# A change to a kernel

A Trainium2 kernel in raw Bass. Each change is traced through the code before it is run; then its result is given, and at the end why.

## The reference

~~~python
import numpy as np
import jax
import jax.numpy as jnp
def _softmax(x, axis=-1):
    return jax.nn.softmax(x, axis=axis)
def _gelu(x):
    return jax.nn.gelu(x, approximate=True)
def _silu(x):
    return jax.nn.silu(x)
def _sigmoid(x):
    return jax.nn.sigmoid(x)
def _layernorm(x, axis=-1, eps=1e-05):
    m = jnp.mean(x, axis=axis, keepdims=True)
    v = jnp.var(x, axis=axis, keepdims=True)
    return (x - m) / jnp.sqrt(v + eps)
def _scatter_add(tgt, idx, src, axis=0):
    return tgt.at[idx].add(src)
def _segment_sum(src, seg, n):
    return jax.ops.segment_sum(src, seg, n)
kernel_name = 'mk_adj_resnorm_d1_adj_r2_e9f370'
def setup_inputs(seed: int=0):
    np.random.seed(seed)
    _w = jnp.asarray
    def _rec_inputs():
        import jax
        import jax.numpy as jnp
        _gk = jax.random.key(seed)
        x = -0.001003 + 1 * jax.random.normal(jax.random.fold_in(_gk, 1), (6144, 128), jnp.float32)
        _a = jax.random.bernoulli(jax.random.fold_in(_gk, 2), 0.000651042, (6144, 6144))
        _a = jnp.logical_or(_a, jnp.swapaxes(_a, -1, -2))
        _a = jnp.logical_or(_a, jnp.eye(6144, dtype=bool))
        adj = _a.astype(jnp.int32)
        return (x, adj)
    x, adj = _rec_inputs()
    def _L0_gnn_setup():
        import jax, jax.numpy as jnp
        import numpy as np
        M = 6144
        N = 6144
        D = 128
        TEMPERATURE = 0.07
        NEG_PAD = jnp.float32(-2 ** 32 + 1)
        key = jax.random.key(seed)
        k1, k2, k3, k4 = jax.random.split(key, 4)
        xx_anchor = jax.random.normal(k1, (M, D), dtype=jnp.float32)
        inp = jax.random.normal(k2, (N, D), dtype=jnp.float32)
        adj = (jax.random.uniform(k3, (M, N)) < 0.002).astype(jnp.int32)
        limit = jnp.sqrt(6.0 / (D + D)).astype(jnp.float32)
        weight = jax.random.uniform(k4, (D, D), minval=-limit, maxval=limit, dtype=jnp.float32)
        return {'xx_anchor': xx_anchor, 'input': inp, 'adj': adj, 'weight': weight}
    _L0_gnn_all = _L0_gnn_setup()
    _L0_gnn_in = {k: v for k, v in _L0_gnn_all.items() if k in ('input', 'weight')}
    del _L0_gnn_all
    return {'x': x, 'adj': adj, 'L0_gnn_input': _L0_gnn_in['input'], 'L0_gnn_weight': _L0_gnn_in['weight']}
def reference(x, adj, L0_gnn_input, L0_gnn_weight):
    import jax
    import jax.numpy as jnp
    def _L0_gnn_ref(xx_anchor, input, adj, weight):
        import jax, jax.numpy as jnp
        import numpy as np
        M = 6144
        N = 6144
        D = 128
        TEMPERATURE = 0.07
        NEG_PAD = jnp.float32(-2 ** 32 + 1)
        anchor_adj = jnp.einsum('md,de,ne->mn', xx_anchor, weight, input)
        scores = jnp.where(adj > 0, anchor_adj, NEG_PAD)
        atten = jax.nn.softmax(scores / TEMPERATURE, axis=1)
        return atten @ input
    x = _layernorm(x + _L0_gnn_ref(x, L0_gnn_input, adj, L0_gnn_weight), axis=-1)
    return x
_drawn_inputs = setup_inputs
def setup_inputs(seed=0):
    import zlib
    import numpy as np
    out = dict(_drawn_inputs(seed))
    spreads = {}
    factors = {}
    for name, (base, spread) in spreads.items():
        noise = np.random.default_rng([zlib.crc32(name.encode()), seed]).standard_normal(out[name].shape)
        drawn = base * np.exp(spread * noise) if base else spread * noise
        out[name] = jnp.asarray(drawn.astype(out[name].dtype))
    for name, factor in factors.items():
        out[name] = (out[name] * factor).astype(out[name].dtype)
    return out
~~~

## The kernel

This version passes the check below.

~~~python
from contextlib import ExitStack
import concourse.bass as bass
from concourse import mybir
P = 128
TEMPERATURE = 0.07
EPS = 1e-5
MASKED = -(2.0**100)
TINY = 2.0**-40
PROB_SHIFT = 2.0**14
EXP_BITS = 0x7F800000
class Steps:
    def __init__(self, eng, sem):
        self.eng, self.sem, self.base, self.n = eng, sem, 0, 0
    def done(self, ins):
        ins.then_inc(self.sem, 1)
        self.n += 1
        self.eng.wait_ge(self.sem, self.base + self.n)
    def enter(self, base):
        self.base, self.n = base, 0
def settle(eng, passed):
    eng.sem_inc(passed, 1)
def wait(eng, sem, value):
    if not isinstance(value, int) or value > 0:
        eng.wait_ge(sem, value)
def build(nc, x, adj, inp, weight, out):
    f32, f16, bf16, i32 = mybir.dt.float32, mybir.dt.float16, mybir.dt.bfloat16, mybir.dt.int32
    ALU, ACT, AX = mybir.AluOpType, mybir.ActivationFunctionType, mybir.AxisListType
    M, D = x.shape
    N = inp.shape[0]
    TILES = 4
    QUARTERS = 4
    CH = 512
    BLOCKS = 12
    QCOLS = N // QUARTERS
    CHUNKS = QCOLS // CH
    GROUPS = M // (TILES * P)
    UNITS = GROUPS * QUARTERS
    NB, MB = N // P, M // P
    assert QCOLS == BLOCKS * P and CHUNKS == 3 and TILES * CHUNKS == BLOCKS and D == P
    LAG = 2
    DVE_TILES, POOL_TILES = (0, 2), (1, 3)
    ctx = ExitStack()
    with ctx:
        def sb(name, shape, dt):
            return ctx.enter_context(nc.sbuf_tensor(name, shape, dt))
        def sem(name):
            return ctx.enter_context(nc.semaphore(name))
        kT = [sb(f"kT_{h}", [P, N], f16) for h in ("high", "low")]
        v = [sb(f"v_{h}", [P, NB, D], f16) for h in ("high", "low")]
        qT = [sb(f"qT_{h}", [P, M], f16) for h in ("high", "low")]
        qg = [sb(f"qg_{h}", [P, TILES * P], f16) for h in ("high", "low")]
        scores = sb("scores", [P, 2, TILES, QCOLS], f32)
        adj_sb = sb("adj_sb", [P, TILES, QCOLS], i32)
        mask = sb("mask", [P, TILES, QCOLS], bf16)
        pT = [sb(f"pT_{h}", [P, 3, CH], f16) for h in ("high", "low")]
        oT = sb("oT", [P, TILES * P], f32)
        acc = sb("acc", [P, TILES, D], f32)
        peak = sb("peak", [P, TILES, 2, 1 + CHUNKS], f32)
        nbias = sb("nbias", [P, TILES], f32)
        shrink = sb("shrink", [P, QUARTERS, TILES], f32)
        sums = sb("sums", [P, QUARTERS, TILES, CHUNKS], f32)
        usum = sb("usum", [P, TILES], f32)
        total = sb("total", [P, TILES], f32)
        rtotal = sb("rtotal", [P, TILES], f32)
        x_res = sb("x_res", [P, TILES, D], f32)
        y = sb("y", [P, TILES, D], f32)
        bn = sb("bn", [P, TILES, 6], f32)
        meanvar = sb("meanvar", [P, TILES, 2], f32)
        rstd = sb("rstd", [P, TILES], f32)
        o_sb = sb("o_sb", [P, TILES, D], f32)
        ident = sb("ident", [P, P], f32)
        w_sb = sb("w_sb", [P, D], f32)
        xT = sb("xT", [P, 2, CH], f32)
        mags = sb("mags", [P, P], f32)
        pow2 = sb("pow2", [P, P], f32)
        wide = sb("wide", [P, 4], f32)
        rec = sb("rec", [P, 3], f32)
        k_scale = sb("k_scale", [P, 1], f32)
        q_scale = sb("q_scale", [P, 1], f32)
        e_scale = sb("e_scale", [P, 1], f32)
        ne_scale = sb("ne_scale", [P, 1], f32)
        o_scale = sb("o_scale", [P, 1], f32)
        half = sb("half", [P, 1], f32)
        S = [ctx.enter_context(nc.psum_tensor(f"S{b}", [P, CH], f32)) for b in range(3)]
        T = [ctx.enter_context(nc.psum_tensor(f"T{b}", [P, CH], f32)) for b in range(3)]
        O = [ctx.enter_context(nc.psum_tensor(f"O{b}", [P, CH], f32)) for b in range(2)]
        v_raw = scores[:, 1].rearrange("p t c -> p (t c)").rearrange("p (b d) -> p b d", d=D)
        x_raw = scores[:, 0].rearrange("p t c -> p (t c)").rearrange("p (b d) -> p b d", d=D)
        v_in, x_in, w_in = sem("v_in"), sem("x_in"), sem("w_in")
        zeroed, ident_ready = sem("zeroed"), sem("ident_ready")
        mags_ready, mags_turned, pow2_ready, pow2_spread, scales_ready = (
            sem("mags_ready"), sem("mags_turned"), sem("pow2_ready"), sem("pow2_spread"), sem("scales_ready"))
        turned, high_set, low_set = sem("turned"), sem("high_set"), sem("low_set")
        xT_ready, q_ready = sem("xT_ready"), sem("q_ready")
        qhigh_set, qlow_set = sem("qhigh_set"), sem("qlow_set")
        v_high, v_low = sem("v_high"), sem("v_low")
        adj_in = [sem(f"adj_in{i}") for i in range(TILES)]
        mask_ready = [sem(f"mask_ready{i}") for i in range(TILES)]
        qg_ready = sem("qg_ready")
        s_ready, s_used, peak_ready, bias_ready = sem("s_ready"), sem("s_used"), sem("peak_ready"), sem("bias_ready")
        exp_done, t_ready, high_ready, low_ready = sem("exp_done"), sem("t_ready"), sem("high_ready"), sem("low_ready")
        pv_done, oT_ready, o_back, merged = sem("pv_done"), sem("oT_ready"), sem("o_back"), sem("merged")
        dve_step, pool_step = sem("dve_step"), sem("pool_step")
        dve_passed, pool_passed = sem("dve_passed"), sem("pool_passed")
        shrunk = sem("shrunk")
        xres_in, stats_ready, out_ready, stored = sem("xres_in"), sem("stats_ready"), sem("out_ready"), sem("stored")
        def exists(U):
            return not isinstance(U, int) or 0 <= U < UNITS
        def periods(eng, period, steps=None, per_group=0):
            for U in (-2, -1, 0):
                period(U, U % QUARTERS, U // QUARTERS)
            at = steps.n if steps else 0
            with eng.Fori(0, GROUPS - 1) as g:
                if steps:
                    steps.enter(g * per_group + at)
                for q in range(1, QUARTERS + 1):
                    period(g * QUARTERS + q, q % QUARTERS, g + q // QUARTERS)
                if steps:
                    assert steps.n == per_group, steps.n
            if steps:
                steps.enter((GROUPS - 1) * per_group + at)
            for U in range(UNITS - 3, UNITS + 1):
                period(U, U % QUARTERS, U // QUARTERS)
        block = ctx.enter_context(nc.Block())
        @block.sync
        def _(sp):
            sp.sem_inc(stored, 1)
            sp.dma_start(v_raw, inp.rearrange("(b p) d -> p b d", p=P)).then_inc(v_in, 16)
            sp.dma_start(w_sb[:], weight).then_inc(w_in, 16)
            sp.dma_start(x_raw, x.rearrange("(b p) d -> p b d", p=P)).then_inc(x_in, 16)
            def load_adj(U, q, g, i):
                rows = adj[bass.ds(g * (TILES * P) + i * P, P), q * QCOLS:(q + 1) * QCOLS]
                sp.dma_start(adj_sb[:, i], rows).then_inc(adj_in[i], 16)
            def load_x(g):
                rows = x[bass.ds(g * (TILES * P), TILES * P), :].rearrange("(t p) d -> p t d", p=P)
                sp.dma_start(x_res[:], rows).then_inc(xres_in, 16)
            for i in range(TILES):
                load_adj(0, 0, 0, i)
            load_x(0)
            def period(U, q, g):
                for ahead, i in ((1, 3), (1, 2), (2, 1), (2, 0)):
                    V = U + ahead
                    if exists(V) and exists(V + 1):
                        wait(sp, mask_ready[i], (V + 1) * (CHUNKS if i in DVE_TILES else 1))
                        vq = (q + ahead + 1) % QUARTERS
                        load_adj(V + 1, vq, g + (q + ahead + 1) // QUARTERS, i)
                if q == 0 and exists(U - 1):
                    sp.wait_ge(out_ready, 1 + TILES * g)
                    rows = out[bass.ds((g - 1) * (TILES * P), TILES * P), :].rearrange("(t p) d -> p t d", p=P)
                    sp.dma_start(rows, o_sb[:]).then_inc(stored, 16)
                    if exists(U):
                        load_x(g)
            periods(sp, period)
            sp.wait_ge(stored, 1 + 16 * GROUPS)
        @block.gpsimd
        def _(pool):
            steps = Steps(pool, pool_step)
            pool.sem_inc(out_ready, 1)
            nc.gpsimd.memset(ident[:], 0.0).then_inc(zeroed, 1)
            pool.wait_ge(zeroed, 1)
            nc.gpsimd.affine_select(out=ident[:], in_=ident[:], compare_op=ALU.not_equal, fill=1.0, base=0,
                                    pattern=[[-1, P]], channel_multiplier=1).then_inc(ident_ready, 1)
            steps.done(nc.gpsimd.memset(half[:], -0.5))
            def copy_q(g, i):
                for h in range(2):
                    last = nc.gpsimd.tensor_copy(qg[h][:, i * P:(i + 1) * P], qT[h][:, bass.ds(g * (TILES * P) + i * P, P)])
                last.then_inc(qg_ready, 1)
            def make_mask(V, i):
                pool.wait_ge(adj_in[i], 16 * (V + 1))
                wait(pool, s_used, BLOCKS * (V - 1) + CHUNKS * (i + 1))
                settle(pool, pool_passed)
                nc.gpsimd.tensor_scalar(mask[:, i], adj_sb[:, i], 0.0, MASKED, ALU.is_le, ALU.mult).then_inc(mask_ready[i], 1)
            def period(U, q, g):
                if q == 3 and exists(U + 1) and exists(U):
                    pool.wait_ge(s_ready, BLOCKS * (U + 1))
                    copy_q(g + 1, 3)
                if exists(U + 1):
                    make_mask(U + 1, 3)
                if exists(U + 2):
                    make_mask(U + 2, 1)
                if q == 2 and exists(U) and exists(U + 2):
                    for i in range(3):
                        pool.wait_ge(s_ready, BLOCKS * (U + 1) + CHUNKS * (i + 1))
                        copy_q(g + 1, i)
                if isinstance(U, int) and U == -2:
                    pool.wait_ge(qhigh_set, M // CH)
                    pool.wait_ge(qlow_set, M // CH)
                    for i in range(TILES):
                        copy_q(0, i)
                if q == 0 and exists(U - 1):
                    for t in range(TILES):
                        pool.wait_ge(stats_ready, TILES * (g - 1) + t + 1)
                        if t == 0:
                            wait(pool, stored, 1 + 16 * (g - 1))
                        settle(pool, pool_passed)
                        r = rstd[:, t:t + 1]
                        steps.done(nc.gpsimd.tensor_scalar(r, meanvar[:, t, 1:2], 1.0, EPS, ALU.mult, ALU.add))
                        steps.done(nc.gpsimd.tensor_tensor(r, r, half[:], ALU.pow))
                        settle(pool, pool_passed)
                        nc.gpsimd.tensor_scalar(o_sb[:, t], y[:, t], meanvar[:, t, 0:1], r,
                                                ALU.subtract, ALU.mult).then_inc(out_ready, 1)
            periods(pool, period, steps, 2 * TILES)
        @block.tensor
        def _(pe):
            def product_of_x(b):
                pe.wait_ge(xT_ready, b + 1)
                if b >= 2:
                    pe.wait_ge(qlow_set, b - 1)
                nc.tensor.matmul(S[b % 2][:], w_sb[:], xT[:, b % 2], start=True, stop=True).then_inc(q_ready, 1)
            pe.sem_inc(o_back, 1)
            pe.wait_ge(ident_ready, 1)
            pe.wait_ge(mags_ready, 1)
            nc.tensor.transpose(S[0][:, 0:P], mags[:], ident[:]).then_inc(mags_turned, 1)
            pe.wait_ge(pow2_ready, 1)
            nc.tensor.matmul(S[1][:, 0:4], pow2[:], ident[:, 0:4], start=True, stop=True).then_inc(pow2_spread, 1)
            for b in range(2 * (N // CH)):
                if b == 0:
                    pe.wait_ge(v_in, 16)
                if b >= N // CH + 3:
                    pe.wait_ge(xT_ready, b - 2 - N // CH)
                elif b >= 3:
                    pe.wait_ge(low_set, b - 2)
                if b == N // CH:
                    pe.wait_ge(x_in, 16)
                    pe.wait_ge(w_in, 16)
                raw = v_raw if b < N // CH else x_raw
                for j in range(CH // P):
                    last = nc.tensor.transpose(T[b % 3][:, j * P:(j + 1) * P], raw[:, (b * CH // P + j) % NB, :], ident[:])
                last.then_inc(turned, 1)
                if b > N // CH:
                    product_of_x(b - N // CH - 1)
            product_of_x(N // CH - 1)
            def scores_of(U, q, k):
                V, vq = U + 1, (q + 1) % QUARTERS
                i, c = divmod(k, CHUNKS)
                wait(pe, s_used, BLOCKS * V + k - 2)
                if vq == 0 and c == 0:
                    pe.wait_ge(qg_ready, V + i + 1)
                cols = slice(vq * QCOLS + c * CH, vq * QCOLS + (c + 1) * CH)
                rows = slice(i * P, (i + 1) * P)
                bank = S[k % 3]
                nc.tensor.matmul(bank[:], qg[0][:, rows], kT[0][:, cols], start=True, stop=False)
                nc.tensor.matmul(bank[:], qg[0][:, rows], kT[1][:, cols], start=False, stop=False)
                nc.tensor.matmul(bank[:], qg[1][:, rows], kT[0][:, cols], start=False, stop=True).then_inc(s_ready, 1)
            def turn(U, q, k):
                c = k // 4
                if k % 4 == 0:
                    pe.wait_ge(exp_done, BLOCKS * U + CHUNKS * (TILES - 1) + c + 1)
                wait(pe, low_ready, BLOCKS * U + k - 2)
                for i in range(TILES):
                    last = nc.tensor.transpose(T[k % 3][:, i * P:(i + 1) * P], scores[:, q % 2, i, k * P:(k + 1) * P], ident[:])
                last.then_inc(t_ready, 1)
            def product(U, q, j):
                pe.wait_ge(low_ready, BLOCKS * U + j + 1)
                if j == 0:
                    wait(pe, merged, 1 + TILES * (U - 1))
                    if isinstance(U, int) and U == 0:
                        pe.wait_ge(v_high, 1)
                        pe.wait_ge(v_low, 1)
                n = q * BLOCKS + j
                a = dict(start=(j == 0), stop=False)
                nc.tensor.matmul(O[q % 2][:], v[0][:, n, :], pT[0][:, j % 3], **a)
                nc.tensor.matmul(O[q % 2][:], v[0][:, n, :], pT[1][:, j % 3], start=False, stop=False)
                nc.tensor.matmul(O[q % 2][:], v[1][:, n, :], pT[0][:, j % 3], start=False,
                                 stop=(j == BLOCKS - 1)).then_inc(pv_done, 1)
            def turn_back(U, q):
                pe.wait_ge(oT_ready, U + 1)
                for i in range(TILES):
                    last = nc.tensor.transpose(O[q % 2][:, i * P:(i + 1) * P], oT[:, i * P:(i + 1) * P], ident[:])
                last.then_inc(o_back, 1)
            def period(U, q, g):
                for k in range(BLOCKS):
                    if exists(U + 1):
                        scores_of(U, q, k)
                    if k == 0:
                        if exists(U - 1):
                            product(U - 1, (q - 1) % QUARTERS, BLOCKS - LAG)
                        if exists(U):
                            turn(U, q, k)
                        continue
                    if exists(U):
                        turn(U, q, k)
                    if k >= LAG:
                        if exists(U):
                            product(U, q, k - LAG)
                    elif exists(U - 1):
                        product(U - 1, (q - 1) % QUARTERS, BLOCKS + k - LAG)
                    if k == 3 and exists(U - 1):
                        turn_back(U - 1, (q - 1) % QUARTERS)
            periods(pe, period)
        @block.scalar
        def _(act):
            act.wait_ge(scales_ready, 1)
            for b in range(N // CH):
                act.wait_ge(turned, b + 1)
                nc.scalar.activation(kT[0][:, b * CH:(b + 1) * CH], T[b % 3][:], ACT.Copy, scale=k_scale[:]).then_inc(high_set, 1)
            for b in range(M // CH + 1):
                if b < M // CH:
                    act.wait_ge(turned, N // CH + b + 1)
                    if b >= 2:
                        act.wait_ge(q_ready, b - 1)
                    nc.scalar.copy(xT[:, b % 2], T[b % 3][:]).then_inc(xT_ready, 1)
                if b >= 1:
                    act.wait_ge(q_ready, b)
                    nc.scalar.activation(qT[0][:, (b - 1) * CH:b * CH], S[(b - 1) % 2][:], ACT.Copy,
                                         scale=q_scale[:]).then_inc(qhigh_set, 1)
            nc.scalar.activation(v[0][:], v_raw, ACT.Copy, scale=k_scale[:]).then_inc(v_high, 1)
            def exponentials(V, vq, i, c):
                if c == 0:
                    act.wait_ge(bias_ready, TILES * V + i + 1)
                    if vq:
                        nc.scalar.activation(shrink[:, vq, i:i + 1], peak[:, i, vq % 2, 0:1], ACT.Exp,
                                             bias=nbias[:, i:i + 1], scale=e_scale[:]).then_inc(shrunk, 1)
                p = scores[:, vq % 2, i, c * CH:(c + 1) * CH]
                nc.scalar.activation(p, p, ACT.Exp, bias=nbias[:, i:i + 1], scale=e_scale[:],
                                     accum_out=sums[:, vq, i, c:c + 1]).then_inc(exp_done, 1)
            def split_high(U, q, k):
                act.wait_ge(t_ready, BLOCKS * U + k + 1)
                wait(act, pv_done, BLOCKS * U + k - 2)
                nc.scalar.activation(pT[0][:, k % 3], T[k % 3][:], ACT.Copy, scale=PROB_SHIFT).then_inc(high_ready, 1)
            def period(U, q, g):
                for k in range(BLOCKS):
                    if k < CHUNKS:
                        if exists(U):
                            exponentials(U, q, TILES - 1, k)
                    elif exists(U + 1):
                        exponentials(U + 1, (q + 1) % QUARTERS, k // CHUNKS - 1, k % CHUNKS)
                    if exists(U):
                        split_high(U, q, k)
                    if k == 2 and exists(U - 1):
                        act.wait_ge(pv_done, BLOCKS * U)
                        wait(act, o_back, 1 + U - 1)
                        nc.scalar.copy(oT[:], O[(q - 1) % 2][:]).then_inc(oT_ready, 1)
            periods(act, period)
        @block.vector
        def _(dve):
            steps = Steps(dve, dve_step)
            dve.sem_inc(merged, 1)
            steps.done(nc.vector.memset(mags[:], 0.0))
            dve.wait_ge(w_in, 16)
            nc.vector.tensor_reduce(mags[:, 2:3], w_sb[:], AX.X, ALU.max, apply_absolute_value=True)
            dve.wait_ge(v_in, 16)
            nc.vector.tensor_reduce(mags[:, 0:1], v_raw, AX.XY, ALU.max, apply_absolute_value=True)
            dve.wait_ge(x_in, 16)
            nc.vector.tensor_reduce(mags[:, 1:2], x_raw, AX.XY, ALU.max, apply_absolute_value=True).then_inc(mags_ready, 1)
            dve.wait_ge(mags_turned, 1)
            steps.done(nc.vector.tensor_reduce(pow2[:, 0:1], S[0][:, 0:P], AX.X, ALU.max))
            steps.done(nc.vector.tensor_scalar(pow2[:, 0:1], pow2[:, 0:1], TINY, None, ALU.max))
            steps.done(nc.vector.tensor_scalar(pow2[:, 1:2].bitcast(i32), pow2[:, 0:1].bitcast(i32), EXP_BITS, None,
                                               ALU.bitwise_and))
            nc.vector.tensor_copy(pow2[:, 2:P], pow2[:, 1:2].to_broadcast([P, P - 2]))
            nc.vector.tensor_copy(pow2[:, 0:1], pow2[:, 1:2]).then_inc(pow2_ready, 1)
            dve.wait_ge(pow2_spread, 1)
            steps.done(nc.vector.tensor_copy(wide[:], S[1][:, 0:4]))
            steps.done(nc.vector.tensor_scalar(rec[:].bitcast(i32), wide[:, 0:3].bitcast(i32), -1.0, float(254 << 23),
                                               ALU.mult, ALU.add))
            nc.vector.tensor_scalar(k_scale[:], rec[:, 0:1], 2.0**14, None, ALU.mult)
            nc.vector.tensor_scalar(q_scale[:], rec[:, 1:2], rec[:, 2:3], 2.0**6, ALU.mult, ALU.mult)
            nc.vector.tensor_scalar(o_scale[:], wide[:, 0:1], 2.0**-14 / PROB_SHIFT, None, ALU.mult)
            steps.done(nc.vector.tensor_scalar(e_scale[:], wide[:, 0:1], wide[:, 1:2], 2.0**-20 / TEMPERATURE,
                                               ALU.mult, ALU.mult))
            steps.done(nc.vector.tensor_tensor(e_scale[:], e_scale[:], wide[:, 2:3], ALU.mult))
            nc.vector.tensor_scalar(ne_scale[:], e_scale[:], -1.0, None, ALU.mult).then_inc(scales_ready, 1)
            dve.wait_ge(scales_ready, 1)
            for b in range(N // CH):
                dve.wait_ge(high_set, b + 1)
                cols = slice(b * CH, (b + 1) * CH)
                nc.vector.scalar_tensor_tensor(out=kT[1][:, cols], in0=T[b % 3][:], scalar=k_scale[:], in1=kT[0][:, cols],
                                               op0=ALU.mult, op1=ALU.subtract).then_inc(low_set, 1)
            for b in range(M // CH):
                dve.wait_ge(qhigh_set, b + 1)
                cols = slice(b * CH, (b + 1) * CH)
                nc.vector.scalar_tensor_tensor(out=qT[1][:, cols], in0=S[b % 2][:], scalar=q_scale[:], in1=qT[0][:, cols],
                                               op0=ALU.mult, op1=ALU.subtract).then_inc(qlow_set, 1)
            dve.wait_ge(v_high, 1)
            nc.vector.scalar_tensor_tensor(out=v[1][:], in0=v_raw, scalar=k_scale[:], in1=v[0][:],
                                           op0=ALU.mult, op1=ALU.subtract).then_inc(v_low, 1)
            dve.wait_ge(v_low, 1)
            def make_mask(V, i, c):
                if c == 0:
                    dve.wait_ge(adj_in[i], 16 * (V + 1))
                    wait(dve, s_used, BLOCKS * (V - 1) + CHUNKS * (i + 1))
                cols = slice(c * CH, (c + 1) * CH)
                nc.vector.tensor_scalar(mask[:, i, cols], adj_sb[:, i, cols], 0.0, MASKED,
                                        ALU.is_le, ALU.mult).then_inc(mask_ready[i], 1)
            def add_mask(V, vq, k):
                i, c = divmod(k, CHUNKS)
                dve.wait_ge(s_ready, BLOCKS * V + k + 1)
                if i in DVE_TILES:
                    dve.wait_ge(mask_ready[i], CHUNKS * V + c + 1)
                elif c == 0:
                    dve.wait_ge(mask_ready[i], V + 1)
                settle(dve, dve_passed)
                cols = slice(c * CH, (c + 1) * CH)
                nc.vector.tensor_tensor_reduce(out=scores[:, vq % 2, i, cols], in0=S[k % 3][:], in1=mask[:, i, cols],
                                               scale=1.0, scalar=-3e38, op0=ALU.add, op1=ALU.max,
                                               accum_out=peak[:, i, vq % 2, 1 + c:2 + c]).then_inc(s_used, 1)
                if c == CHUNKS - 1:
                    dve.wait_ge(s_used, BLOCKS * V + k + 1)
                    wait(dve, exp_done, BLOCKS * (V - 1) + CHUNKS * (i + 1))
                    first = 1 if vq == 0 else 0
                    top = peak[:, i, (vq + 1) % 2, 0:1]
                    steps.done(nc.vector.tensor_reduce(top, peak[:, i, vq % 2, first:], AX.X, ALU.max))
                    nc.vector.tensor_scalar(nbias[:, i:i + 1], top, ne_scale[:], None, ALU.mult).then_inc(bias_ready, 1)
            def split_low(U, q, k):
                dve.wait_ge(high_ready, BLOCKS * U + k + 1)
                nc.vector.scalar_tensor_tensor(out=pT[1][:, k % 3], in0=T[k % 3][:], scalar=PROB_SHIFT, in1=pT[0][:, k % 3],
                                               op0=ALU.mult, op1=ALU.subtract).then_inc(low_ready, 1)
            def merge(U, q, g, t):
                if t == 0:
                    dve.wait_ge(o_back, 1 + U + 1)
                    wait(dve, merged, 1 + TILES * U)
                part = O[q % 2][:, t * P:(t + 1) * P]
                if q == 0:
                    nc.vector.tensor_copy(acc[:, t], part).then_inc(merged, 1)
                else:
                    nc.vector.scalar_tensor_tensor(out=acc[:, t], in0=acc[:, t], scalar=shrink[:, q, t:t + 1], in1=part,
                                                   op0=ALU.mult, op1=ALU.add).then_inc(merged, 1)
            def row_sums(U, q, k):
                if k == 3:
                    steps.done(nc.vector.tensor_reduce((total if q == 0 else usum)[:], sums[:, q], AX.X, ALU.add))
                if q > 0 and k == 5:
                    steps.done(nc.vector.tensor_tensor(total[:], total[:], shrink[:, q], ALU.mult))
                if q > 0 and k == 7:
                    steps.done(nc.vector.tensor_tensor(total[:], total[:], usum[:], ALU.add))
            def finish(g, t):
                if t == 0:
                    steps.done(nc.vector.reciprocal(rtotal[:], total[:]))
                    steps.done(nc.vector.tensor_scalar(rtotal[:], rtotal[:], o_scale[:], None, ALU.mult))
                    dve.wait_ge(xres_in, 16 * (g + 1))
                    dve.wait_ge(merged, 1 + TILES * QUARTERS * (g + 1))
                    wait(dve, out_ready, 1 + TILES * g)
                steps.done(nc.vector.scalar_tensor_tensor(out=y[:, t], in0=acc[:, t], scalar=rtotal[:, t:t + 1],
                                                          in1=x_res[:, t], op0=ALU.mult, op1=ALU.add))
                steps.done(nc.vector.bn_stats(bn[:, t], y[:, t]))
                settle(dve, dve_passed)
                nc.vector.bn_aggr(meanvar[:, t], bn[:, t]).then_inc(stats_ready, 1)
            def period(U, q, g):
                for k in range(BLOCKS):
                    if exists(U + 1):
                        add_mask(U + 1, (q + 1) % QUARTERS, k)
                    if exists(U):
                        split_low(U, q, k)
                    if 3 <= k < 6 and exists(U + 1):
                        make_mask(U + 1, 2, k - 3)
                    if k >= 9 and exists(U + 2):
                        make_mask(U + 2, 0, k - 9)
                    if exists(U - 1):
                        row_sums(U - 1, (q - 1) % QUARTERS, k)
                        if 4 <= k < 8:
                            merge(U - 1, (q - 1) % QUARTERS, g, k - 4)
                        if k >= 8 and q == 0:
                            finish(g - 1, k - 8)
            per_group = TILES * QUARTERS + 3 * (QUARTERS - 1) + 1 + 2 + 2 * TILES
            periods(dve, period, steps, per_group)
_INS = ["x", "adj", "L0_gnn_input", "L0_gnn_weight"]
_OUTS = [((6144, 128), "float32")]
def kernel(**inputs):
    import numpy as _np
    import concourse.bacc as _bacc
    from concourse import mybir as _mybir
    from concourse.bass_utils import run_bass_kernel_spmd as _run
    nc = _bacc.Bacc("TRN2", target_bir_lowering=False, num_devices=1)
    arrays, args = {}, []
    for name in _INS:
        a = _np.ascontiguousarray(inputs[name])
        arrays[f"in_{name}_dram"] = a
        args.append(nc.dram_tensor(f"in_{name}_dram", a.shape, _mybir.dt.from_np(a.dtype), kind="ExternalInput").ap())
    for i, (shape, dtype) in enumerate(_OUTS):
        dt = _mybir.dt.from_np(_np.dtype(dtype))
        args.append(nc.dram_tensor(f"out_{i}_dram", shape, dt, kind="ExternalOutput").ap())
    build(nc, *args)
    r = _run(nc, [arrays], core_ids=[0])
    return r.results[0]["out_0_dram"]
~~~

## The check

Each version is built for the chip and then run in the instruction-level simulator with its race detector on. The run must end, and the outputs must be finite and agree with the reference within bounds. A version can fail by a data race, a semaphore race, a deadlock, NaN or inf, wrong values, a read of memory that it has not written, or a refusal by the build. The simulator fills memory that was never written with NaN and refuses most reads of bytes that still belong to an earlier tile.

## Change 1, to the kernel above

~~~diff
--- before.py
+++ after.py
@@ -38,6 +38,7 @@
     NB, MB = N // P, M // P
     assert QCOLS == BLOCKS * P and CHUNKS == 3 and TILES * CHUNKS == BLOCKS and D == P
     LAG = 2
+    LEAD = 1
     DVE_TILES, POOL_TILES = (0, 2), (1, 3)
     ctx = ExitStack()
     with ctx:
@@ -106,6 +107,9 @@
         xres_in, stats_ready, out_ready, stored = sem("xres_in"), sem("stats_ready"), sem("out_ready"), sem("stored")
         def exists(U):
             return not isinstance(U, int) or 0 <= U < UNITS
+        def score_step(U, q, k):
+            ahead, k = divmod(k + LEAD, BLOCKS)
+            return U + 1 + ahead, (q + 1 + ahead) % QUARTERS, k
         def periods(eng, period, steps=None, per_group=0):
             for U in (-2, -1, 0):
                 period(U, U % QUARTERS, U // QUARTERS)
@@ -176,10 +180,10 @@
                     copy_q(g + 1, 3)
                 if exists(U + 1):
                     make_mask(U + 1, 3)
-                if exists(U + 2):
-                    make_mask(U + 2, 1)
-                if q == 2 and exists(U) and exists(U + 2):
-                    for i in range(3):
+                for i in range(3):
+                    if i == 2 and exists(U + 2):
+                        make_mask(U + 2, 1)
+                    if q == 2 and exists(U) and exists(U + 2):
                         pool.wait_ge(s_ready, BLOCKS * (U + 1) + CHUNKS * (i + 1))
                         copy_q(g + 1, i)
                 if isinstance(U, int) and U == -2:
@@ -230,8 +234,7 @@
                 if b > N // CH:
                     product_of_x(b - N // CH - 1)
             product_of_x(N // CH - 1)
-            def scores_of(U, q, k):
-                V, vq = U + 1, (q + 1) % QUARTERS
+            def scores_of(V, vq, k):
                 i, c = divmod(k, CHUNKS)
                 wait(pe, s_used, BLOCKS * V + k - 2)
                 if vq == 0 and c == 0:
@@ -270,8 +273,9 @@
                 last.then_inc(o_back, 1)
             def period(U, q, g):
                 for k in range(BLOCKS):
-                    if exists(U + 1):
-                        scores_of(U, q, k)
+                    V, vq, vk = score_step(U, q, k)
+                    if exists(V):
+                        scores_of(V, vq, vk)
                     if k == 0:
                         if exists(U - 1):
                             product(U - 1, (q - 1) % QUARTERS, BLOCKS - LAG)
@@ -419,17 +423,17 @@
             def row_sums(U, q, k):
                 if k == 3:
                     steps.done(nc.vector.tensor_reduce((total if q == 0 else usum)[:], sums[:, q], AX.X, ALU.add))
+                if q > 0 and k == 4:
+                    steps.done(nc.vector.tensor_tensor(total[:], total[:], shrink[:, q], ALU.mult))
                 if q > 0 and k == 5:
-                    steps.done(nc.vector.tensor_tensor(total[:], total[:], shrink[:, q], ALU.mult))
-                if q > 0 and k == 7:
                     steps.done(nc.vector.tensor_tensor(total[:], total[:], usum[:], ALU.add))
             def finish(g, t):
                 if t == 0:
                     steps.done(nc.vector.reciprocal(rtotal[:], total[:]))
                     steps.done(nc.vector.tensor_scalar(rtotal[:], rtotal[:], o_scale[:], None, ALU.mult))
                     dve.wait_ge(xres_in, 16 * (g + 1))
-                    dve.wait_ge(merged, 1 + TILES * QUARTERS * (g + 1))
                     wait(dve, out_ready, 1 + TILES * g)
+                dve.wait_ge(merged, 2 + TILES * QUARTERS * (g + 1) - TILES + t)
                 steps.done(nc.vector.scalar_tensor_tensor(out=y[:, t], in0=acc[:, t], scalar=rtotal[:, t:t + 1],
                                                           in1=x_res[:, t], op0=ALU.mult, op1=ALU.add))
                 steps.done(nc.vector.bn_stats(bn[:, t], y[:, t]))
@@ -437,20 +441,21 @@
                 nc.vector.bn_aggr(meanvar[:, t], bn[:, t]).then_inc(stats_ready, 1)
             def period(U, q, g):
                 for k in range(BLOCKS):
-                    if exists(U + 1):
-                        add_mask(U + 1, (q + 1) % QUARTERS, k)
+                    V, vq, vk = score_step(U, q, k)
+                    if exists(V):
+                        add_mask(V, vq, vk)
                     if exists(U):
                         split_low(U, q, k)
                     if 3 <= k < 6 and exists(U + 1):
                         make_mask(U + 1, 2, k - 3)
-                    if k >= 9 and exists(U + 2):
-                        make_mask(U + 2, 0, k - 9)
+                    if 6 <= k < 9 and exists(U + 2):
+                        make_mask(U + 2, 0, k - 6)
                     if exists(U - 1):
                         row_sums(U - 1, (q - 1) % QUARTERS, k)
                         if 4 <= k < 8:
                             merge(U - 1, (q - 1) % QUARTERS, g, k - 4)
-                        if k >= 8 and q == 0:
-                            finish(g - 1, k - 8)
+                        if 6 <= k < 10 and q == 0:
+                            finish(g - 1, k - 6)
             per_group = TILES * QUARTERS + 3 * (QUARTERS - 1) + 1 + 2 + 2 * TILES
             periods(dve, period, steps, per_group)
 _INS = ["x", "adj", "L0_gnn_input", "L0_gnn_weight"]
~~~

### Trace

1. The hunks in order.
 - `LEAD = 1` is a constant.
 - `score_step` maps (U, q, k) to a unit, quarter and chunk one step later.
 - The pool loop now issues `make_mask(U + 2, 1)` between `copy_q` 1 and 2, touching `mask[1]`, `qg`, `mask_ready[1]` and `qg_ready`.
 - `scores_of` takes (V, vq, k), and the PE period uses `score_step`, touching `S` banks, `s_ready` and `qg_ready`.
 - `row_sums` moves its product to k=4 and its sum to k=5, on `total`.
 - `finish` waits for `merged` per tile.
 - The DVE period uses `score_step`, makes mask 0 at k=6..8, and runs `finish` at k=6..9.

2. Does `score_step` cover every chunk once? U=-2, q=2, k=11 gives divmod(12, 12)=(1, 0), so V=0, vq=0, chunk 0. U=-1 gives chunks 1..11 of unit 0, then chunk 0 of unit 1. There are 12 groups, 48 units, and the loop's U runs 1..44, so V reaches 46, which exists. U=45 ends with unit 47 chunk 0. U=46 does 47's chunks 1..11, and its k=11 gives V=48, which `exists` rejects. PE and DVE use the same function, so `s_ready` values stay in sequence.

3. Is the first score's bank free? Unit 0 chunk 0 writes S[0], which the preparation also used. `pe.wait_ge(qg_ready, 1)` is met by `copy_q(0, 0)`, and that follows `qhigh_set` and `qlow_set` at 12, so both readers of S have finished. Later chunks wait for `s_used` 12V+k-2, the release of the chunk three back. Since 12 is a multiple of 3, bank k%3 rotates without a seam between units.

4. At period U, k=11, `add_mask(U + 2, ..., 0)` writes `scores[:, U%2, 0, 0:512]` while unit U is still being turned. Does that overwrite live probabilities? Turn k reads columns 128k to 128k+127, so columns 0:512 belong to turns 0..3. Turn 11 reads 1408:1536. The DVE waits for `s_ready` 12(U+2)+1, raised by a matmul issued after turns 0..10. The Trainium skill's TensorE page says MATMULs complete in program order, and a transpose is one.
 Chunk 1 (512:1024) needs turns 4..7 done. Chunk 2 (1024:1536) is produced at U+1, k=1, after turn 11 in PE order. All three are covered by the `s_ready` wait. The exponentials of unit U had to finish before those turns, through `exp_done`.

5. Startup aliasing: `x_raw` is slot 0 and `v_raw` slot 1. The write of unit 0 follows PE's preparation transposes through `s_ready`, and the DVE has passed `x_in` and its own reductions. Slot 1 is first written at U=-1, k=11, after `dve.wait_ge(v_low, 1)`, which follows `v_high`. Nothing still reads the raw data.

6. Do masks arrive before use in DVE order? Within a step `add_mask` precedes `make_mask`. Tile 2 chunks 6, 7, 8 now fall at k=5, 6, 7; their masks are made at k=3, 4, 5. Tile 0 of U+2 is made at k=6, 7, 8 and used at k=11, then k=0, 1. With the old k=9..11 placement, chunk 0 would still precede its use at k=11; the new one has more room.
 Overwrites: mask 0 waits for `s_used` 12(U+1)+3, reached at k=1 of the same period. Mask 2 waits for 12U+9, from the period before. Neither self-wait can block.

7. Could `adj` loads stall this? Mask 0 of U+2 needs the load SP issues last in period U-1. That load waits for `mask_ready[0]` 3(U+2), which is DVE period U-1, k=8, and for `mask_ready[1]` U+2, which is pool period U-1. That pool mask needs `s_used` 12U+6, at DVE period U-1, k=4. Every edge points backward, so DVE k=6 of period U gets its data.

8. Pool at q=2: it waits for `s_ready` 12(U+1)+3 (PE k=1), copies 0; +6 (k=4), copies 1; mask 1 needs `s_used` +6 (DVE k=4); then +9 (PE k=7), copies 2. PE at k=11 needs `qg_ready` U+3, only copy 0. Is there a cycle? Chunks through 5 of U+1 need mask 1 of U+1, made one pool period earlier, so no. Copy 3 at q=3 waits for `s_ready` 12(U+1), met at the previous period's k=10, and serves chunk 9 at k=8. For q other than 2 the loop still makes mask 1 at i=2. At U=-2 `exists(U)` skips the copies and mask (0, 1) has a non-positive `s_used`, skipped by `wait`.

9. `peak` and `nbias`: the DVE runs one step earlier against ACT. Tile ends are now at k=1, 4, 7, 10. Each still waits for `exp_done` 12(V-1)+3(i+1) before writing `top` and `nbias`, so the old bias is no longer read. For tile 3 that is ACT period U, k=2, needing `bias_ready` of unit U from the period before. The partial `peak[:, 0, U%2, 1]` written at k=11 has only DVE readers, already stepped past.
 ACT's shrink reads element 0 of the slot, which the partial writes never touch.

10. `row_sums`: k=3 reduces, k=4 multiplies by `shrink`, k=5 adds `usum`, each through `steps.done`. Unit U-1's `shrink` and `sums` come from ACT work no later than period U-1, k=2, and the DVE has since passed `high_ready` for later ACT work. `finish` starts at k=6 and reads `total` after its last update at k=5.

11. `finish` arithmetic, first group: the wait is 2+16-4+t, so 14 at t=0. The initial 1 plus 12 earlier merges plus merge 0 is 14. At t=3 it is 17, all sixteen. Merge t is at k=4+t, `finish` t at k=6+t, so the awaited increment is always earlier on the same engine. `out_ready` and `xres_in` concern output and loads from earlier periods and cannot depend on merge 3. The `y` and `meanvar` reuse guard remains at t=0.

12. Step counts: each period still has four tile ends, so 16 + 9 + 1 + 2 + 8 = 36 holds in the loop. The prologue has 0, 4, 4 tile ends, and `at = steps.n` absorbs any total. The pool count of 8 is unaffected.

13. PE and DVE interlock: turn k waits for `low_ready` of k-3. That split follows DVE chunk k-2, scored by PE three steps back. Score chunk c waits for use of c-3, three DVE steps back. The exponentials at ACT k=3 need the bias from DVE k=1, now earlier than before. No operand, engine or buffer size changed.

14. Weighing: the riskiest access is the early write into `scores` slot U%2 at k=11, closed by `dve.wait_ge(s_ready, BLOCKS * V + k + 1)` over PE order. Waits, counts and masks all agree. The forecast is a pass, with residual doubt over details of the race detector that the page does not show.

Verdict before the run: it passes the check (chance of passing: 90 in 100).

### Result

The version passed the check.

## Why change 1 passed

A near version deadlocked:

~~~text
DeadlockException: Deadlock detected!
simulate(): machine quiescent with 14 timeline(s) still parked — deadlock:
  Core 0: DVE waits for an instruction of its own.
  The program has branches, so an instruction said to be still to come may never run.
  Core 0: DVE is stuck at I-3857 (EventSemaphore, just before kernel.py:437): merged (Sem139) is 16 and must be >= 17. DVE I-3302 (TensorCopy, kernel.py:419) adds 1 on each pass of its loop, and DVE is stuck in that loop at I-3857; 31 more instructions would add to it.
[cut]
~~~

From that version to this one:

~~~diff
--- before.py
+++ after.py
@@ -433,6 +433,6 @@
                     steps.done(nc.vector.tensor_scalar(rtotal[:], rtotal[:], o_scale[:], None, ALU.mult))
                     dve.wait_ge(xres_in, 16 * (g + 1))
-                    dve.wait_ge(merged, 1 + TILES * QUARTERS * (g + 1))
                     wait(dve, out_ready, 1 + TILES * g)
+                dve.wait_ge(merged, 2 + TILES * QUARTERS * (g + 1) - TILES + t)
                 steps.done(nc.vector.scalar_tensor_tensor(out=y[:, t], in0=acc[:, t], scalar=rtotal[:, t:t + 1],
                                                           in1=x_res[:, t], op0=ALU.mult, op1=ALU.add))
~~~

The tightest place is `finish` at `6 <= k < 10` beside `merge` at `4 <= k < 8`, both on DVE. In each step `merge` is traced before `finish`, so when `finish` reaches t=0 at k=6, merges 0, 1 and 2 have been issued and merge 3 still lies at k=7.

For the first group `merged` then can reach 1 + 12 + 3 = 16. The near version waited there for `1 + TILES * QUARTERS * (g + 1)`, which is 17. The message shows exactly this: `merged` "is 16 and must be >= 17", and "DVE waits for an instruction of its own". The missing increment stood behind the wait in DVE's own stream, and the other engines then parked.

The passing line, `dve.wait_ge(merged, 2 + TILES * QUARTERS * (g + 1) - TILES + t)`, asks for 14, 15, 16, 17 at k=6, 7, 8, 9. Merge t is issued at k=4+t, two steps before it is awaited, and `finish` at t reads only `acc[:, t]`, so the smaller value is enough.

The unchanged wait was safe in the first kernel because `finish` began at k=8, after merge 3. The rule, that an engine's stream cannot pass a wait whose increment comes later in that stream, is shown by the message and the code. A chip run of either version is not run.

The trace in hindsight. The forecast was right, and step 11 decided it: 1 + 12 + merge 0 = 14 at t=0, 17 at t=3, each increment earlier in DVE's order. It did not recount the removed 17 at k=6, which is the value that hangs.

Recounted: `score_step` ends at unit 47, with V=48 rejected; tile ends fall at k=1, 4, 7, 10; tile 2 masks at k=3..5 precede use at k=5..7; steps sum to 16 + 9 + 1 + 2 + 8 = 36.

Step 14 ranked the early write into `scores` as riskiest; the near run shows the `merged` wait was the fragile one. The pass settles its doubt about the race detector for the simulator only.

To carry over. When a consumer loop is moved earlier on the engine that also issues its producers, recount each wait against the increments already issued at that step. A total that was safe after the last producer hangs once the consumer overlaps them.
